# A change to a kernel

A Trainium2 kernel in raw Bass. Each change is traced through the code before it is run; then its result is given, and at the end why.

## The inputs

From the reference program:

~~~python
kernel_name = 'mk_lm_tower_d1_tok_ids1024_r4_c0cdb6'
~~~

The reference program's inputs, by name, type and shape:

~~~text
x: int32 [4, 1024]
L0_tok_coeff_weight: float32 [50257, 4]
L0_tok_base_embed_weight: float32 [4, 256]
L0_tok_lang_bias: float32 [4, 256]
L0_attn_Wv: float32 [256, 256]
L0_attn_bv: float32 [256]
L0_attn_Wo: float32 [256, 256]
L0_attn_bo: float32 [256]
L0_ffn_moe_router: float32 [256, 8]
L0_ffn_moe_w13: float32 [8, 256, 1024]
L0_ffn_moe_w2: float32 [8, 512, 256]
~~~

## The kernel

This version passes the check below. Parts that the changes do not touch are left out, as marked.

~~~python
import math
from contextlib import ExitStack
import concourse.bass as bass
from concourse import mybir
F32 = mybir.dt.float32
BF16 = mybir.dt.bfloat16
F16 = mybir.dt.float16
I32 = mybir.dt.int32
U32 = mybir.dt.uint32
ALU = mybir.AluOpType
ACT = mybir.ActivationFunctionType
X = mybir.AxisListType.X
ds = bass.ds
P = 128
NBATCH, S, D = 4, 1024, 256
T = NBATCH * S
NT = T // P
KT = S // P
H = 16
DK = D // H
NB = 4
NA = NB + 1
E, FF = 8, 512
PART = 32
NSPLIT = 6
HG = H // 4
XR0 = 64
XC0 = XR0 + NA
XROWS = XC0 + NB
QROWS = XROWS + NA * NA
ONE_PAIR = 0x3F803F80
NJ = D // DK
NR = S // NJ
ETILES = 2 * T // P + E
ECOLS = ETILES + 2
USUAL = ETILES - 4
SAFE = 40.0
XW = D + 2
DE = D + E
# ... lines 40 to 42 left out
XBUF = 4
WIDE, BUFS, RING = 3, 2, 4
EARLY = 3
GROUPS = NBATCH * HG
GITEMS = 4 * 2 * KT
GQUADS = GITEMS // 4
ITEMS = GROUPS * GITEMS
# ... lines 50 to 55 stand in the diff
class Carve:
    def __init__(self, room):
        self.room, self.at = room, 0
    def __call__(self, name, shape, dt=F32):
        size = 2 if dt in (BF16, F16) else 4
        n = math.prod(shape[1:])
        words = -(-n * size // 4)
        view = self.room[0:shape[0], self.at:self.at + words]
        self.at += -(-words // 8) * 8
        assert self.at <= self.room.shape[1], (name, self.at, self.room.shape)
        if dt != F32:
            view = view.bitcast(dt)
        if n * size % 4:
            view = view[:, 0:n]
        if len(shape) > 2:
            names = "abcdef"[0:len(shape) - 1]
            view = view.rearrange(f"p ({' '.join(names)}) -> p {' '.join(names)}", **dict(zip(names[1:], shape[2:])))
        return view
class Chain:
    def __init__(self, eng, sem):
        self.eng, self.sem, self.n = eng, sem, 0
    def __call__(self, instruction):
        self.n += 1
        instruction.then_inc(self.sem, 1)
        self.eng.wait_ge(self.sem, self.n)
def attention(g, ins, out, sem, tmp, early, late, initial):
    PS, w13, w2 = g.PS, ins["w13"], ins["w2"]
# ... lines 83 to 91 left out
    kn, kr = early("kn", [XC0, NA, H]), early("kr", [XC0, H * PART])
    xtok = late("xtok", [P, KT, QROWS])
    ak_one, ak_rep = late("ak_one", [P, KT, PART], BF16), late("ak_rep", [P, KT, 4, PART], BF16)
# ... lines 95 to 102 stand in the diff
    const_ready, gathered = sem("const_ready"), [sem(f"gathered{b}") for b in range(NBATCH)]
    kr_ready, kq_in, kr_copied, kr_saved = sem("kr_ready"), sem("kq_in"), sem("kr_copied"), sem("kr_saved")
    dve_out, pe_step, va_zeroed, xq_set = sem("w_dve_out"), sem("w_pe_step"), sem("va_zeroed"), sem("xq_set")
    submax, exped, xtok_ready, va_ready = sem("submax"), sem("exped"), sem("xtok_ready"), sem("va_ready")
    ak_ready, xT_mm, xT_copied = sem("ak_ready"), sem("xT_mm"), sem("xT_copied")
    ak_mm, ak_copied, xq_copied = sem("ak_mm"), sem("ak_copied"), sem("xq_copied")
# ... lines 109 to 118 stand in the diff
    h1s, xn, rows = tmp("h1s", [P, 2, 2, DE]), tmp("xn", [P, 2, D]), tmp("rows", [P, 2, 2, XW], I32)
    rows_h, rows_f = rows[:].bitcast(F16), rows[:].bitcast(F32)
    top, top_i, top_f = tmp("top", [P, 2, 8]), tmp("top_i", [P, 2, 8], U32), tmp("top_f", [P, 2, 2])
    picked, chosen = tmp("picked", [P, 4, E]), tmp("chosen", [P, 2, E], BF16)
    run = tmp("run", [P, 2, 2, E])
    place, prod = tmp("place", [P, 2, E]), tmp("prod", [P, 2, 2 * E])
    pos, pos_i = tmp("pos", [P, 4]), tmp("pos_i", [P, 2, 4], I32)
    stats, var, seed = tmp("stats", [P, 2, 6]), tmp("var_h", [P, 2]), tmp("seed", [P, 2], I32)
# ... lines 127 to 133 stand in the diff
    apart, apart_j, apart_i = tmp("apart", [P, NT, E]), tmp("apart_j", [P, NT]), tmp("apart_i", [P, 4], I32)
    apart_f, near, near_p, flags = tmp("apart_f", [P, 4]), tmp("near", [P, NT]), tmp("near_p", [P, 1]), tmp("flags", [1, 2])
    table_s, table_f = tmp("table_s", [P, P], I32), tmp("table_f", [P, P])
# ... lines 137 to 142 stand in the diff
    folded, fold_read, rden_step = sem("folded"), sem("fold_read"), sem("rden_step")
    blk_zeroed, z_turned, z_placed = sem("blk_zeroed"), sem("z_turned"), sem("z_placed")
    heads_ready = sem("heads_ready")
    h_mm, h_copied, chosen_ready = sem("h_mm"), sem("h_copied"), sem("chosen_ready")
    rank_mm, rank_read, pos_ready = sem("rank_mm"), sem("rank_read"), sem("pos_ready")
    gap_ready, gap_done, rows_ready = sem("gap_ready"), sem("gap_done"), sem("rows_ready")
    h_stored, x_stored = [sem("h_stored0"), sem("h_stored1")], [sem("x_stored0"), sem("x_stored1")]
    noted, dve_step = [sem("noted0"), sem("noted1")], sem("p_dve_step")
    w_in, w_hi, w_lo = [sem(f"w_in{k}") for k in range(WB)], sem("w_hi"), sem("w_lo")
    wo_in, blank_in, ex_in = sem("wo_in"), sem("blank_in"), sem("ex_in")
    router_mm, router_copied = sem("router_mm"), sem("router_copied")
# ... lines 154 to 160 stand in the diff
    for e in range(E):
        for c in range(2):
            pieces.append((w13[e, P * c:P * c + P, :], g.w13_p[:, 0, c, e, :], g.w13_p[:, 1, c, e, :]))
# ... lines 164 to 166 left out
    BESIDE = W13 + EARLY
    def raw(n):
        piece = w_raw[:, n % WB, :]
        return piece if n < W13 else piece.rearrange("p (c d) -> p c d", c=4)
# ... lines 171 to 179 left out
    def tile_of(grp, kk):
        return KT * (grp // HG) + 2 * (grp % HG) + kk
    def sync(sp):
        out_rows = out[0:T].rearrange("(t p) d -> p t d", p=P)
        x_rows = g.xrows.rearrange("(t p) d -> p t d", p=P)
        def load(n):
            if n >= WB:
                sp.wait_ge(w_lo, n - WB + 1)
            sp.dma_start(raw(n), pieces[n][0]).then_inc(w_in[n % WB], 16)
        def store_h(grp):
            t = tile_of(grp, 0)
            sp.wait_ge(h_copied, 2 * grp + 2)
            sp.dma_start(out_rows[:, t:t + 2], h1s[:, grp % 2, :, 0:D]).then_inc(h_stored[grp % 2], 16)
        def store_x(grp):
            t = tile_of(grp, 0)
            sp.wait_ge(rows_ready, grp + 1)
            sp.dma_start(x_rows[:, t:t + 2], rows[:, grp % 2]).then_inc(x_stored[grp % 2], 16)
        def weights_and_keys():
            sp.dma_start(g.xi[:], ins["x_t"]).then_inc(x_in, 16)
            sp.dma_start(base_s[:], ins["bases"]).then_inc(small_in, 16)
            sp.dma_start(lb_s[:], ins["lbias"]).then_inc(small_in, 16)
            for n in range(NB):
                sp.dma_start(cst_s[n:n + 1, :], ins["lbias"][2:3, :]).then_inc(small_in, 16)
            sp.dma_start(bv_s[:], ins["bv_col"]).then_inc(small_in, 16)
            sp.dma_start(wvT_s[:], ins["wvT"].rearrange("(c p) e -> p c e", p=P)).then_inc(wv_in, 16)
            sp.dma_start(g.rt_s[:], ins["router"].rearrange("(c p) e -> p c e", p=P)).then_inc(later_in, 16)
            sp.dma_start(g.bo_col[:], ins["bo_col"]).then_inc(later_in, 16)
            sp.dma_start(g.bo_s[:], ins["bo"]).then_inc(later_in, 16)
# ... lines 208 to 223 left out
        for grp in range(GROUPS):
# ... lines 225 to 247 left out
    def tensor(pe):
# ... lines 249 to 286 left out
        def fold(grp):
            pe.wait_ge(acc_copied, grp + 1)
            pe.wait_ge(u_read, min(2 * grp + 4, 2 * GROUPS))
            if grp >= 1:
                pe.wait_ge(rank_read, grp)
            if initial and grp == 0:
                pe.wait_ge(consts_ready, 1)
                pe.wait_ge(pair_copied, KT)
            batch = preparing(grp, 1)
            if batch is not None:
                pe.wait_ge(xT_copied, 2 * batch + 2)
            batch = preparing(grp, 2)
            if batch is not None:
                pe.wait_ge(own_read, batch + 1)
            for i in range(4):
                last = pe.matmul(PS[:, UB, 64 * i:64 * i + 64], acc_s[:, P * i:P * i + P],
                                 g.fold_sel[:], start=True, stop=True)
            last.then_inc(folded, 1)
        def turn(grp):
            pe.wait_ge(fold_read, grp + 1)
            for kk in range(2):
                last = pe.transpose(PS[0:NR, UB, ZT + P * kk:ZT + P * kk + P],
                                    z[:, grp % 2, 2 * kk:2 * kk + 2].rearrange("p h j n -> p (h j n)"), g.ident[:])
            last.then_inc(z_turned, 1)
        def tile_rows(grp, kk):
            t = tile_of(grp, kk)
            if initial and grp == 0:
                pe.wait_ge(ex_in, 16)
                pe.wait_ge(heads_ready, 1)
                pe.wait_ge(router_copied, 5)
            if initial and grp == HG:
                pe.wait_ge(heads_in, 16 * (NBATCH - 1))
            if kk == 0:
                pe.wait_ge(z_placed, grp + 1)
            else:
# ... lines 322 to 327 stand in the diff
            batch = preparing(grp + 1, 1)
            if batch is not None:
                pe.wait_ge(xT_copied, 2 * batch + 1)
            batch = preparing(grp + 1, 2)
            if batch is not None:
                pe.wait_ge(xq_copied, batch + 1)
            if initial and grp + 1 == GROUPS - HG:
                pe.wait_ge(flag_set, 1)
            pick = chosen[:].rearrange("p t e -> p (t e)")
            pe.matmul(PS[:, UB, TRI:TRI + 2 * E], g.tri_b[:], pick, start=True, stop=True)
            pe.matmul(PS[:, UB, TOT:TOT + 2 * E], g.ones_b[:], pick, start=True, stop=True).then_inc(rank_mm, 1)
# ... lines 339 to 423 left out
        def after(quad):
            grp, at = quad // GQUADS, quad % GQUADS
# ... lines 426 to 457 left out
            if at == 15 and preparing(grp, 1):
                pe.wait_ge(rank_read, grp)
                turn_tokens(preparing(grp, 1), 1, UB)
            if at == 15 and preparing(grp, 2):
                pe.wait_ge(rank_read, grp)
# ... lines 463 to 482 left out
                quad += 1
        while quad < ITEMS // 4:
# ... lines 485 to 499 stand in the diff
            pool.tensor_tensor(pieces[n][2], raw(n), pieces[n][1], ALU.subtract).then_inc(w_lo, 1)
        def note(grp):
            pool.wait_ge(pos_ready, grp + 1)
            for k in range(2):
                for kk in range(2):
                    pool.indirect_dma_start(g.slots, bass.IndirectOffsetOnAxis(
                        pos_i[:, grp % 2, 2 * k + kk:2 * k + kk + 1].bitcast(U32), 0),
                        g.pair_no[:, tile_of(grp, kk), k:k + 1], None,
                        bounds_check=TROWS * P - 1, oob_is_err=True).then_inc(noted[grp % 2], 16)
# ... lines 509 to 517 left out
        def constants():
# ... lines 519 to 538 left out
            pool.sem_inc(consts_ready, 1)
# ... lines 540 to 551 left out
        pool.memset(z_blk[:], 0.0).then_inc(blk_zeroed, 1)
# ... lines 553 to 556 left out
        for grp in range(GROUPS):
            if preparing(grp, 2) is not None:
                values(preparing(grp, 2))
            if initial and grp == GROUPS - HG:
                pool.wait_ge(krb_ready, NBATCH)
            for n in pieces_of(grp):
                pool.wait_ge(w_in[n % WB], 16 * (n // WB + 1))
                pool.tensor_copy(pieces[n][1], raw(n)).then_inc(w_hi, 1)
                low(n)
            if grp >= 1:
# ... lines 567 to 581 stand in the diff
        def gap_exp(grp):
            act.wait_ge(gap_ready, grp + 1)
            act.activation(gap[:, grp % 2, 1, :], gap[:, grp % 2, 0, :], ACT.Exp).then_inc(gap_done, 1)
        def high(n):
            act.wait_ge(w_in[n % WB], 16 * (n // WB + 1))
            act.copy(pieces[n][1], raw(n)).then_inc(w_hi, 1)
        def exponents(batch):
            act.wait_ge(submax, batch + 1)
            act.activation(g.cw[:, KT * batch:KT * batch + KT], g.cw[:, KT * batch:KT * batch + KT], ACT.Exp).then_inc(exped, 1)
        def first_tokens():
# ... lines 592 to 594 left out
            for half in range(2):
                act.wait_ge(xT_mm, half + 1)
                act.copy(g.xT[XR0:QROWS, 512 * half:512 * half + 512], PS[XR0:QROWS, half, :]).then_inc(xT_copied, 1)
            act.wait_ge(ak_mm, 1)
            act.wait_ge(xq_set, 1)
            act.copy(g.xq[0:32, 0:S].rearrange("p (j r) -> p j r", j=NJ),
                     PS[0:32, 2, :].bitcast(BF16).rearrange("p (r j) -> p j r", j=NJ)).then_inc(xq_copied, 1)
            act.copy(g.ak[:, 0:S], PS[:, 2, :].bitcast(BF16)).then_inc(ak_copied, 1)
        if initial:
            first_tokens()
        for u in range(UNITS):
# ... lines 606 to 608 left out
            n, buf, at = len(unit_items(u)), WIDE * (u % BUFS), WIDE * (u % RING)
            act.activation(prob[:, at:at + n, :].rearrange("p n q -> p (n q)"),
                           PS[:, buf:buf + n, :].rearrange("p c q -> p (c q)"), ACT.Exp).then_inc(exp_done, 1)
            if u in gap_units:
                gap_exp(gap_units[u])
            if u in token_units:
                exponents(token_units[u])
# ... lines 616 to 624 stand in the diff
            n = 2 * grp + half
            dve.wait_ge(u_mm, n + 1)
            dve.tensor_copy(u1[:], PS[:, UB, :]).then_inc(u_step, 1)
            dve.wait_ge(u_step, 2 * n + 1)
            dve.scalar_tensor_tensor(ures[:], u1[:], g.part_c[:, 0:1], PS[:, UB, :], ALU.mult, ALU.add).then_inc(u_read, 1)
            dve.wait_ge(u_read, n + 1)
            dve.tensor_copy(u2[:], ures[:]).then_inc(u_step, 1)
# ... lines 632 to 634 left out
            dve.scalar_tensor_tensor(qf[:, grp % 2, 512 * half:512 * half + 512], u2[:], g.part_c[:, 1:2], ures[:],
                                     ALU.mult, ALU.add).then_inc(qf_ready, 1)
            dve.wait_ge(qf_ready, n + 1)
        def fold_out(grp):
            dve.wait_ge(folded, grp + 1)
            sums = PS[:, UB, 0:256].rearrange("p (i s r) -> p i s r", i=4, s=8)
            dve.reciprocal(rden[:], sums[:, :, :, NB]).then_inc(rden_step, 1)
            dve.wait_ge(rden_step, grp + 1)
            for c in range(2):
                sums = PS[:, UB, 0:256].rearrange("p (i c s r) -> p c s i r", i=4, c=2, s=4)
                last = dve.tensor_tensor(z[:, grp % 2, :, 4 * c:4 * c + 4, :], sums[:, c, :, :, 0:NB],
                                         rden[:].rearrange("p i (c s) -> p c s i", c=2)[:, c].unsqueeze(3).to_broadcast([P, 4, 4, NB]),
                                         ALU.mult)
            last.then_inc(fold_read, 1)
        def place_blocks(grp):
            dve.wait_ge(z_turned, grp + 1)
            for i in range(2):
                src = PS[32 * i:32 * i + 32, UB, ZT:ZT + 2 * P].rearrange("p (k q r) -> p k q r", k=2, q=2)
                for jp in range(2):
                    r = NR * i + 32 * jp
                    last = dve.tensor_copy(z_blk[r:r + 32, grp % 2, :, NR * i:NR * i + NR], src[:, :, jp, :])
            last.then_inc(z_placed, 1)
        def copy_rows(grp, kk):
# ... lines 658 to 664 stand in the diff
            for kk in range(2):
                last = dve.max(top[:, kk, :], logit[:, kk, :])
            link(last)
            for kk in range(2):
                last = dve.max_index(top_i[:, kk, :], top[:, kk, :], logit[:, kk, :])
            link(last)
            link(dve.tensor_copy(top_f[:], top_i[:, :, 0:2].rearrange("p t k -> p k t")))
            link(dve.tensor_tensor(picked[:], g.iota_e.unsqueeze(1).to_broadcast([P, 4, E]),
                                   top_f[:].rearrange("p k t -> p (k t)").unsqueeze(2).to_broadcast([P, 4, E]), ALU.is_equal))
            dve.tensor_tensor(chosen[:], picked[:, 0:2, :], picked[:, 2:4, :], ALU.add).then_inc(chosen_ready, 1)
        def normalise(grp):
# ... lines 676 to 687 left out
            for scale in (1.0, 0.25, 0.0625):
                link(dve.scalar_tensor_tensor(t1[:], y[:], scale, y[:], ALU.mult, ALU.mult))
                link(dve.tensor_tensor(t1[:], t1[:], var[:], ALU.mult))
                link(dve.scalar_tensor_tensor(y[:], t1[:], -3.0, y[:], ALU.add, ALU.mult))
            dve.tensor_tensor(spread[:], top[:, :, 1], top[:, :, 0], ALU.subtract)
# ... lines 693 to 698 stand in the diff
                dve.wait_ge(x_stored[grp % 2], 16 * (grp // 2))
            for kk in range(2):
                last = dve.tensor_scalar(xn[:, kk, :], h[:, kk, :], rstd[:, kk:kk + 1], mean[:, kk:kk + 1], ALU.mult, ALU.add)
# ... lines 702 to 707 stand in the diff
            link(dve.tensor_scalar(even[:], gap[:, grp % 2, 1, :], 1.0, None, ALU.add))
            link(dve.reciprocal(w[:, :, 0], even[:]))
            dve.scalar_tensor_tensor(w[:, :, 1], gap[:, grp % 2, 1, :], -1.0, w[:, :, 0], ALU.add, ALU.mult).then_inc(rows_ready, 1)
        def rank_read_out(grp):
            now, then = run[:, grp % 2], run[:, (grp + 1) % 2]
            dve.wait_ge(rank_mm, grp + 1)
            link(dve.tensor_tensor(now[:, 1, :], now[:, 0, :], PS[:, UB, TOT:TOT + E], ALU.add))
            dve.tensor_tensor(then[:, 0, :], now[:, 1, :], PS[:, UB, TOT + E:TOT + 2 * E], ALU.add)
            dve.tensor_tensor(place[:].rearrange("p t e -> p (t e)"), PS[:, UB, TRI:TRI + 2 * E],
                              now.rearrange("p t e -> p (t e)"), ALU.add).then_inc(rank_read, 1)
        def places_out(grp):
            dve.wait_ge(rank_read, grp + 1)
            link(dve.tensor_tensor(prod[:], picked[:].rearrange("p (k t) e -> p k (t e)", k=2),
                                   place[:].rearrange("p t e -> p (t e)").unsqueeze(1).to_broadcast([P, 2, 2 * E]), ALU.mult))
            link(dve.reduce_sum(pos[:], prod[:].rearrange("p k (t e) -> p (k t) e", e=E), X))
            if grp >= 2:
                dve.wait_ge(noted[grp % 2], 64 * (grp // 2))
            dve.tensor_copy(pos_i[:, grp % 2, :], pos[:]).then_inc(pos_ready, 1)
            dve.wait_ge(pos_ready, grp + 1)
            t = tile_of(grp, 0)
            dve.tensor_tensor(apart[:, t:t + 2, :], picked[:, 2:4, :], picked[:, 0:2, :], ALU.subtract)
            link(dve.tensor_scalar(apart_i[:], pos_i[:, grp % 2, :], 7, SLOTS - 1, ALU.logical_shift_right, ALU.bitwise_and))
            link(dve.tensor_copy(apart_f[:], apart_i[:]))
            link(dve.tensor_tensor(apart_j[:, t:t + 2], apart_f[:, 2:4], apart_f[:, 0:2], ALU.subtract))
        def tiles_out():
            count = run[:, GROUPS % 2, 0, :]
            link(dve.tensor_tensor(ahead[:], count, g.expert_base[:], ALU.subtract))
            link(dve.tensor_scalar(count_i[:], ahead[:], float(P - 1), None, ALU.add))
            link(dve.tensor_scalar(count_i[:], count_i[:], 7, None, ALU.logical_shift_right))
            link(dve.tensor_copy(tiles[:], count_i[:]))
            src = tiles
# ... lines 739 to 743 left out
            dve.tensor_scalar(first[0][:, 0:E - 1], first[3][:, 1:E], g.row_no[:], None, ALU.is_le)
            link(dve.tensor_scalar(tiles[:], tiles[:], float(SLOTS), None, ALU.min))
            link(dve.tensor_scalar(ahead[:, 0:E - 1], tiles[:, 0:E - 1], -1.0, float(SLOTS), ALU.mult, ALU.add))
# ... lines 747 to 762 stand in the diff
            link(dve.tensor_tensor(near[:], near[:], apart_j[:], ALU.add))
            link(dve.tensor_tensor(near[:], near[:], near[:], ALU.mult))
            link(dve.tensor_scalar(near[:], near[:], 1.0, None, ALU.is_le))
            dve.reduce_sum(near_p[:], near[:], X).then_inc(near_ready, 1)
        def tokens_shifted(batch):
            cw = g.cw[:, KT * batch:KT * batch + KT]
            dve.wait_ge(gathered[batch], 16 * KT)
            link(dve.tensor_reduce(tmax[:], cw, X, ALU.max))
            dve.tensor_tensor(cw, cw, tmax[:].unsqueeze(2).to_broadcast([P, KT, NB]), ALU.subtract).then_inc(submax, 1)
# ... lines 772 to 783 left out
        def tokens_normal(batch):
# ... lines 785 to 795 left out
            dve.tensor_tensor(xtok[:, :, XROWS:QROWS].rearrange("p t (n m) -> p t n m", n=NA),
                              xa.unsqueeze(3).to_broadcast([P, KT, NA, NA]),
                              xa.unsqueeze(2).to_broadcast([P, KT, NA, NA]), ALU.mult).then_inc(xtok_ready, 1)
# ... lines 799 to 955 left out
        for grp in range(GROUPS):
# ... lines 957 to 1006 left out
                tokens_out(preparing(grp, 1), 0)
            if preparing(grp, 2):
# ... lines 1009 to 1042 stand in the diff
    part, rest = tmp("rm_part", [H, 2, 512], BF16), tmp("rm_rest", [H, 2, 512])
    u_s, rmax = tmp("u_s", [P, HG, 4, P]), tmp("rmax", [P, NT, H])
    kr = tmp("rm_kr", [XC0, H * PART])
    kr_back = sem("rm_kr_back")
    zeroed, replicated, u_mm, u_copied = sem("rm_zeroed"), sem("rm_replicated"), sem("rm_u_mm"), sem("rm_u_copied")
    tile_in, scored, maxed, negated = sem("rm_tile_in"), sem("rm_scored"), sem("rm_maxed"), sem("rm_negated")
    turned, taken = sem("rm_turned"), sem("rm_taken")
    def sync(sp):
        sp.wait_ge(zeroed, 2)
        for k in range(4):
            sp.dma_start(xTr[32 * k:32 * k + NA, :], g.xT[XR0:XC0, 0:T]).then_inc(replicated, 16)
        sp.dma_start(kr[XR0:XC0, :], g.kr_rows).then_inc(kr_back, 16)
        sp.wait_ge(replicated, 64)
        sp.wait_ge(kr_back, 16)
    def vector(dve):
        dve.sem_inc(u_copied, FREE)
        dve.sem_inc(maxed, FREE)
        dve.memset(xTr[:], 0.0).then_inc(zeroed, 1)
        dve.memset(u_s[:], 0.0).then_inc(zeroed, 1)
        dve.wait_ge(zeroed, 2)
        with dve.Fori(0, NBATCH) as b:
            with dve.Fori(0, KT) as q:
                t = b * KT + q
                dve.wait_ge(u_mm, t + FREE)
                dve.tensor_copy(xtile[XR0:XC0, 0, :], g.xT[XR0:XC0, ds(t * P, P)]).then_inc(tile_in, 1)
# ... lines 1068 to 1073 left out
                for h in range(H):
                    dve.wait_ge(scored, t * H + h + 1 + FREE)
                    m = 2 + 2 * (h % 2)
                    dve.tensor_reduce(rmax[:, ds(t, 1), h], PS[:, m:m + 2, :].rearrange("p b k -> p (b k)").unsqueeze(1), X, ALU.max).then_inc(maxed, 1)
        dve.wait_ge(maxed, NT * H + FREE)
        dve.tensor_scalar(rmax[:], rmax[:], -1.0, None, ALU.mult).then_inc(negated, 1)
        link = Chain(dve, taken)
# ... lines 1081 to 1094 left out
    def tensor(pe):
        pe.sem_inc(u_mm, FREE)
        pe.sem_inc(scored, FREE)
# ... lines 1098 to 1117 left out
        for n in range(8):
            for i in range(4):
# ... lines 1120 to 1126 stand in the diff
    xs = xs_w[:].bitcast(F16)
    act_s, hid = spare("act_s", [P, FF]), spare("hid", [P, FF])
    halves, hidT = tmp("halves", [P, XBUF, 2, FF], BF16), tmp("hidT", [P, XBUF, 8, P], BF16)
    y_s, weight = tmp("y_s", [P, XBUF, D]), tmp("weight", [P, 2])
    xs_in, hT_in = [sem(f"xs_in{k}") for k in range(XBUF)], [sem(f"hT_in{k}") for k in range(XBUF)]
    y_out = [sem("y_out0"), sem("y_out1")]
# ... lines 1133 to 1144 stand in the diff
        with eng.If(more < 1):
            body(USUAL // XBUF - 1, True)
        with eng.If(more > 0):
# ... lines 1148 to 1150 left out
    def sync(sp):
        def turn_x(k, round_):
            sp.wait_ge(xs_in[k], 16 * round_ + 16)
            sp.sem_inc(sp_step, 1)
            sp.dma_start_transpose(xsT[:, k], xs[:, k, 0:4 * P]).then_inc(xT_in[k], 16)
        def turn_hidden(k, j):
            sp.wait_ge(split_step, j + 1)
            sp.sem_inc(sp_step, 1)
            sp.dma_start_transpose(hidT[:, k, 0:4], halves[:, k, 0]).then_inc(hT_in[k], 16)
            sp.wait_ge(hid_split, j + 1)
            sp.sem_inc(sp_step, 1)
# ... lines 1162 to 1170 left out
    def gpsimd(pool):
        def gather(j):
            pool.indirect_dma_start(xs_w[:, j % XBUF, :], None, g.xrows,
                                    bass.IndirectOffsetOnAxis(g.idx_tok[:, j:j + 1].bitcast(U32), 0),
                                    bounds_check=T - 1, oob_is_err=False).then_inc(xs_in[j % XBUF], 16)
        pool.sem_inc(y_free, XBUF + 1)
# ... lines 1177 to 1182 stand in the diff
                pool.sem_inc(y_free, 1)
            if m >= 1 and apart == 1:
                pool.wait_ge(y_out[(m - 1) % 2], 16 * ((m - 1) // 2 + 1))
            pool.wait_ge(y_copied, m + 1 + FREE)
            pool.indirect_dma_start(out, bass.IndirectOffsetOnAxis(g.idx_tok[:, m:m + 1].bitcast(U32), 0),
                                    y_s[:, m % XBUF, :], None, bounds_check=T + 2 * P - 1, oob_is_err=True,
                                    compute_op=ALU.add).then_inc(y_out[m % 2], 16)
        def run(tiles, apart):
            for j in range(XBUF, tiles):
                pool.wait_ge(weighed, j - XBUF + 1)
                pool.wait_ge(up_mm, j - XBUF + 1)
                gather(j)
                if j >= XBUF + 3:
                    scatter(j - XBUF - 3, apart)
            for m in range(tiles - XBUF - 3, tiles):
# ... lines 1198 to 1203 stand in the diff
        with pool.If(more < 1):
            run(USUAL, 2)
    def tensor(pe):
# ... lines 1207 to 1227 left out
        def body(i, last):
            for k in range(XBUF):
# ... lines 1230 to 1232 left out
                if not last or k == 0:
                    coming = expert(j + 3)
                    pe.wait_ge(xT_in[nk], 16 * (i + (k + 3) // XBUF) + 16)
# ... lines 1236 to 1245 stand in the diff
            act.wait_ge(up_mm, j + 1)
            act.wait_ge(hid_ready, j + FREE)
            act.activation(act_s[:], PS[:, up_bank(k), :], ACT.Silu).then_inc(silu_done, 1)
        def copy_y(k, j):
            act.wait_ge(y_mm, j + 1)
            act.wait_ge(y_free, j + 2)
            act.copy(y_s[:, k, :], PS[:, YB[k % 2], 0:D]).then_inc(y_copied, 1)
        act.sem_inc(y_copied, FREE)
# ... lines 1254 to 1262 left out
    def vector(dve):
        def hidden(k, j, round_):
            pair = xs_w[:, k, D:XW].bitcast(F32)
            dve.wait_ge(xT_in[k], 16 * round_ + 16)
            dve.tensor_scalar(weight[:, k % 2:k % 2 + 1], g.second[:, ds(j, 1) if not isinstance(j, int) else slice(j, j + 1)],
                              pair[:, 1:2], pair[:, 0:1], ALU.mult, ALU.add).then_inc(weighed, 1)
            dve.wait_ge(weighed, j + 1)
# ... lines 1270 to 1274 left out
            dve.wait_ge(split_step, j + 1)
            dve.tensor_tensor(halves[:, k, 1], hid[:], halves[:, k, 0], ALU.subtract).then_inc(hid_split, 1)
# ... lines 1277 to 1283 stand in the diff
def tower(nc, ins, out):
    with ExitStack() as whole:
# ... lines 1286 to 1288 left out
        def sem(name):
            if name not in made:
                made[name] = whole.enter_context(nc.semaphore(name))
            return made[name]
        g = Parts()
        g.PS = whole.enter_context(nc.psum_tensor("PS", [P, 8, 512], F32))
# ... lines 1295 to 1298 left out
        g.ident = held("ident", [P, P])
# ... lines 1300 to 1302 left out
        g.ones = held("ones", [P, P])
        g.iota_i, g.iota_r = held("iota_i", [P, P], I32), held("iota_r", [P, P])
        g.spare_row, g.blank = held("spare_row", [P, ECOLS]), held("blank", [P, P], I32)
        g.pair_no, g.expert_base = held("pair_no", [P, NT, 2], I32), held("expert_base", [P, E])
        g.iota_p = held("iota_p", [P, 1], I32)
        g.part_r, g.part_c, g.row_no = held("part_r", [P, 1]), held("part_c", [P, 2]), held("row_no", [P, 1])
        g.flag, g.more, g.warm = held("flag", [1, 1], I32), held("more", [1, 1], I32), held("warm", [1, 1])
        g.idx_tok, g.second = held("idx_tok", [P, ECOLS], I32), held("second", [P, ECOLS])
        g.tile_expert = held("tile_expert", [1, ECOLS + 1], I32)
# ... lines 1312 to 1314 left out
        g.pair, g.resid = held("pair", [P, KT, DE]), held("resid", [XROWS, DE])
        g.xT = held("xT", [QROWS, T])
# ... lines 1317 to 1326 left out
        room = held("room", [P, ROOM])
        met = sem("met")
        early = w13_room[:, 0:E - 1].rearrange("p e f -> p (e f)")
        late = w13_room[:, E - 1:E].rearrange("p e f -> p (e f)")
# ... lines 1331 to 1354 stand in the diff
                    if program is not None:
                        program(eng)
        def clear(pool):
            for s in used:
                pool.sem_clear(s)
# ... lines 1360 to 1378 stand in the diff
    from concourse import mybir as mb
    from concourse.bass_utils import run_bass_kernel_spmd as run
# ... lines 1381 to 1398 left out
    ins = {name: nc.dram_tensor(name, a.shape, mb.dt.from_np(a.dtype), kind="ExternalInput").ap()
# ... lines 1400 to 1404 left out
~~~

## The check

Each version is built for the chip and then run in the instruction-level simulator with its race detector on. The run must end, and the outputs must be finite and agree with the reference within bounds. A version can fail by a data race, a semaphore race, a deadlock, NaN or inf, wrong values, a read of memory that it has not written, or a refusal by the build. The simulator fills memory that was never written with NaN and refuses most reads of bytes that still belong to an earlier tile.

## Change 1, to the kernel above

~~~diff
--- before.py
+++ after.py
@@ -50,6 +50,7 @@
 UNITS = -(-ITEMS // WIDE)
 EPS = 1e-5
 ROOM = 11000
+EXPERTS_ROOM = 7200
 TINY = 1e-30
 class Parts:
     pass
@@ -95,8 +96,7 @@
     quad, a_res = late("quad", [P, KT, NB, NB]), late("a_res", [P, 2, KT, NA])
     tmax, csum, tvar, tseed = late("tmax", [P, KT]), late("csum", [P, KT]), late("tvar", [P, KT]), late("tseed", [P, KT], I32)
     trstd, tt = late("trstd", [P, KT]), late("tt", [P, KT])
-    kq, own, shift_p = late("kq", [QROWS, H]), tmp("own", [H, 3, NBATCH]), tmp("shift_p", [H, NBATCH], BF16)
-    all_own, worst = tmp("all_own", [H, 1]), tmp("worst", [1, 2])
+    kq = late("kq", [QROWS, H])
     z_c, xa = xtok[:, :, XC0:XROWS], xtok[:, :, XR0:XC0]
     pool_step = sem("a_pool_step")
     x_in, small_in, wv_in, later_in = sem("x_in"), sem("small_in"), sem("wv_in"), sem("later_in")
@@ -109,10 +109,14 @@
     own_mm, own_read, krb_ready = sem("own_mm"), sem("own_read"), sem("krb_ready")
     consts_ready, heads_in = sem("consts_ready"), sem("heads_in")
     all_ready, all_mm, flag_set = sem("all_ready"), sem("all_mm"), sem("flag_set")
-    rc, bo_wide, m_blk = tmp("rc", [P, 2, E]), tmp("bo_wide", [P, 2, H]), tmp("m_blk", [P, 2, 2, 2, NJ, NB])
     u1, u2 = tmp("u1", [P, 512], BF16), tmp("u2", [P, 512], BF16)
-    ures = tmp("ures", [P, 512])
+    ures, rc = tmp("ures", [P, 512]), tmp("rc", [P, 2, E])
+    first_rows = tmp.room[:, 0:XBUF * XW]
+    assert tmp.at >= XBUF * XW
     qf = tmp("qf", [P, 2, S], BF16)
+    bo_wide, m_blk = tmp("bo_wide", [P, 2, H]), tmp("m_blk", [P, 2, 2, 2, NJ, NB])
+    own, shift_p = tmp("own", [H, 3, NBATCH]), tmp("shift_p", [H, NBATCH], BF16)
+    all_own, worst = tmp("all_own", [H, 1]), tmp("worst", [1, 2])
     prob = g.ring.rearrange("p (n q) -> p n q", n=RING * WIDE)
     acc_s, rden = tmp("acc_s", [P, 512]), tmp("rden", [P, 4, 8])
     z, z_blk = tmp("z", [P, 2, 4, NJ // 2, NB]), tmp("z_blk", [P, 2, 2, P])
@@ -127,7 +131,6 @@
     mean, spread, y, t1 = tmp("mean", [P, 2]), tmp("spread", [P, 2]), tmp("y", [P, 2]), tmp("t1_h", [P, 2])
     rstd, gap, even = tmp("rstd_h", [P, 2]), tmp("gap", [P, 2, 2, 2]), tmp("even", [P, 2])
     WB = 3
-    w_raw = tmp("w_raw", [P, WB, 2 * FF])
     count_i, tiles = tmp("count_i", [P, E], I32), tmp("tiles", [P, E])
     first = [tmp(f"first{i}", [P, E]) for i in range(4)]
     ahead, over, row = tmp("ahead", [P, E]), tmp("over", [P, 1]), tmp("row", [P, 1], I32)
@@ -137,6 +140,12 @@
     slot_i, second_i = tmp("slot_i", [P, ECOLS], I32), tmp("second_i", [P, ECOLS], I32)
     te_f = qf[0:1].rearrange("p g q -> p (g q)").bitcast(F32)[:, 0:(E - 1) * ECOLS].rearrange("p (e t) -> p e t", e=E - 1)
     te_sum = tmp("te_sum", [1, ECOLS + 1])
+    late_no, at_tile = tmp("late_no", [P, 2, 2]), tmp("at_tile", [P, 4])
+    at_row, at_row_i = tmp("at_row", [P, 4]), tmp("at_row_i", [P, 4], I32)
+    tmp.at = max(tmp.at, EXPERTS_ROOM)
+    w_raw = tmp("w_raw", [P, WB, 2 * FF])
+    row_hot = acc_s[:].rearrange("p (k r) -> p k r", k=4)
+    tile_hot = z_blk[:].rearrange("p g k r -> p (g k r)")[:, 0:4 * ECOLS].rearrange("p (k t) -> p k t", k=4)
     u_mm, u_read, u_step, qf_ready = sem("u_mm"), sem("u_read"), sem("u_step"), sem("qf_ready")
     scores_ready, exp_done, summed = sem("scores_ready"), sem("exp_done"), sem("a_summed")
     acc_copied = sem("acc_copied")
@@ -154,7 +163,10 @@
     blk_ready, pair_mm, pair_copied = sem("blk_ready"), sem("pair_mm"), sem("pair_copied")
     near_ready, near_mm = sem("near_ready"), sem("near_mm")
     row_ready, table_in, table_copied, table_turned = sem("row_ready"), sem("table_in"), sem("table_copied"), sem("table_turned")
+    scaled, halved, hot_ready = sem("scaled"), sem("halved"), sem("hot_ready")
+    idx_ready, flags_ready, zeroed = sem("idx_ready"), sem("flags_ready"), sem("zeroed")
     ACC, UB = 6, 7
+    LAST = GROUPS - 1
     BC, BCT, PROD, M5T, KMOV, MMASK = range(1, 7)
     ZT, TRI, TOT = 256, 288, 288 + 2 * E
     pieces = []
@@ -322,6 +334,21 @@
                 pe.wait_ge(h_copied, 2 * grp + 1)
             pe.matmul(PS[:, UB, 0:DE], g.xT[0:XROWS, P * t:P * t + P], g.resid[:], start=True, stop=False)
             pe.matmul(PS[:, UB, 0:DE], z_blk[:, grp % 2, kk, :], g.pair[:, t % KT, :], start=False, stop=True).then_inc(h_mm, 1)
+        def last_residuals():
+            for kk in range(2):
+                t = tile_of(LAST, kk)
+                pe.matmul(PS[:, kk, 0:DE], g.xT[0:XROWS, P * t:P * t + P], g.resid[:], start=True, stop=False)
+        def last_rows():
+            pe.wait_ge(z_placed, LAST + 1)
+            for kk in range(2):
+                t = tile_of(LAST, kk)
+                pe.matmul(PS[:, kk, 0:DE], z_blk[:, LAST % 2, kk, :], g.pair[:, t % KT, :], start=False, stop=True).then_inc(h_mm, 1)
+        def slot_table():
+            pe.wait_ge(hot_ready, 1)
+            for k in range(4):
+                pe.matmul(PS[:, 0, 0:ECOLS], row_hot[:, k, :], tile_hot[:, k, :], start=k == 0, stop=False)
+            pe.wait_ge(table_copied, 1)
+            pe.matmul(PS[:, 0, 0:ECOLS], table_f[:], g.ident[:, 0:ECOLS], start=False, stop=True).then_inc(table_turned, 1)
         def rank(grp):
             pe.wait_ge(chosen_ready, grp + 1)
             pe.wait_ge(u_read, min(2 * grp + 6, 2 * GROUPS))
@@ -485,15 +512,14 @@
             sums(quad)
             after(quad)
             quad += 1
-        fold(GROUPS - 1)
-        turn(GROUPS - 1)
-        tile_rows(GROUPS - 1, 0)
-        tile_rows(GROUPS - 1, 1)
-        rank(GROUPS - 1)
+        last_residuals()
+        fold(LAST)
+        turn(LAST)
+        last_rows()
+        rank(LAST)
+        slot_table()
         pe.wait_ge(near_ready, 1)
-        pe.matmul(PS[0:1, 1, 0:1], near_p[:], g.ones[:, 0:1], start=True, stop=True).then_inc(near_mm, 1)
-        pe.wait_ge(table_copied, 1)
-        pe.transpose(PS[:, 0, 0:P], table_f[:], g.ident[:]).then_inc(table_turned, 1)
+        pe.matmul(PS[0:1, 5, 0:1], near_p[:], g.ones[:, 0:1], start=True, stop=True).then_inc(near_mm, 1)
     def gpsimd(pool):
         def low(n):
             pool.wait_ge(w_hi, n + 1)
@@ -567,15 +593,20 @@
                 note(grp - 1)
         for n in range(BESIDE, BESIDE + WB):
             low(n)
-        note(GROUPS - 1)
-        for n in range(BESIDE + WB, len(pieces)):
-            low(n)
         pool.wait_ge(row_ready, 1)
         for k in range(2):
-            pool.wait_ge(noted[k], 64 * (GROUPS // 2))
+            pool.wait_ge(noted[k], 64 * ((GROUPS - k) // 2))
         pool.indirect_dma_start(table_s[:], None, g.table,
                                 bass.IndirectOffsetOnAxis(row[:].bitcast(U32), 0),
                                 bounds_check=TROWS - 1, oob_is_err=True).then_inc(table_in, 16)
+        pool.wait_ge(idx_ready, 1)
+        for k in range(2):
+            pool.wait_ge(h_stored[k], 16 * (GROUPS // 2))
+            pool.wait_ge(x_stored[k], 16 * (GROUPS // 2))
+    def lows_left(pool):
+        for n in range(BESIDE + WB, len(pieces)):
+            pool.wait_ge(w_hi, n + 1)
+            pool.tensor_tensor(pieces[n][2], raw(n), pieces[n][1], ALU.subtract).then_inc(w_lo, 1)
     def scalar(act):
         token_units = {(GITEMS * HG * (batch - 1) + 4 * 12) // WIDE: batch for batch in range(1, NBATCH)} if initial else {}
         gap_units = {(GITEMS * (grp + 2) + 4 * 9) // WIDE: grp for grp in range(GROUPS - 2)}
@@ -616,9 +647,18 @@
         gap_exp(GROUPS - 2)
         act.wait_ge(summed, ITEMS // 4)
         act.wait_ge(w_hi, BESIDE)
-        for n in range(BESIDE, len(pieces)):
+        for n in range(BESIDE, BESIDE + WB):
             high(n)
-        gap_exp(GROUPS - 1)
+        act.wait_ge(scaled, 1)
+        for kk in range(2):
+            last = act.activation(xn[:, kk, :], h1s[:, LAST % 2, kk, 0:D], ACT.Identity, bias=mean[:, kk:kk + 1], scale=rstd[:, kk:kk + 1])
+        last.then_inc(halved, 1)
+        act.wait_ge(halved, 1)
+        act.copy(rows_h[:, LAST % 2, :, 0:D], xn[:]).then_inc(halved, 1)
+        gap_exp(LAST)
+        act.activation(g.warm[0:1, 0:1], g.ident[0:1, 0:1], ACT.Silu)
+        for n in range(BESIDE + WB, len(pieces)):
+            high(n)
     def vector(dve):
         link = Chain(dve, dve_step)
         def query_features(grp, half):
@@ -658,7 +698,7 @@
             dve.wait_ge(h_mm, 2 * grp + kk + 1)
             if kk == 0 and grp >= 2:
                 dve.wait_ge(h_stored[grp % 2], 16 * (grp // 2))
-            dve.tensor_copy(h1s[:, grp % 2, kk, :], PS[:, UB, 0:DE]).then_inc(h_copied, 1)
+            dve.tensor_copy(h1s[:, grp % 2, kk, :], PS[:, kk if grp == LAST else UB, 0:DE]).then_inc(h_copied, 1)
         def choose(grp):
             logit = h1s[:, grp % 2, :, D:DE]
             dve.wait_ge(h_copied, 2 * grp + 2)
@@ -693,6 +733,8 @@
             link(dve.tensor_scalar(rstd[:], y[:], -0.125, None, ALU.mult))
             dve.tensor_tensor(gap[:, grp % 2, 0, :], spread[:], rstd[:], ALU.mult).then_inc(gap_ready, 1)
             link(dve.scalar_tensor_tensor(mean[:], mean[:], -0.5, rstd[:], ALU.mult, ALU.mult))
+            if grp == LAST:
+                dve.sem_inc(scaled, 1)
         def normal_rows(grp):
             h = h1s[:, grp % 2, :, 0:D]
             if grp >= 2:
@@ -702,6 +744,25 @@
             link(last)
             link(dve.tensor_copy(rows_h[:, grp % 2, :, 0:D], xn[:]))
             dve.tensor_tensor(rows_h[:, grp % 2, :, D:2 * D], xn[:], rows_h[:, grp % 2, :, 0:D], ALU.subtract)
+        def last_rows():
+            dve.wait_ge(halved, 2)
+            dve.tensor_tensor(rows_h[:, LAST % 2, :, D:2 * D], xn[:], rows_h[:, LAST % 2, :, 0:D], ALU.subtract)
+        def last_slots():
+            link(dve.tensor_scalar(at_row_i[:], pos_i[:, LAST % 2, :], P - 1, None, ALU.bitwise_and))
+            dve.tensor_copy(at_row[:], at_row_i[:])
+            firsts = prod[:].rearrange("p k (t e) -> p (k t) e", e=E)
+            link(dve.tensor_tensor(firsts, picked[:], first[3][:].unsqueeze(1).to_broadcast([P, 4, E]), ALU.mult))
+            link(dve.reduce_sum(at_tile[:], firsts, X))
+            link(dve.tensor_tensor(at_tile[:], at_tile[:], apart_f[:], ALU.add))
+            for k in range(4):
+                dve.tensor_scalar(row_hot[:, k, :], g.iota_r[:], at_row[:, k:k + 1], None, ALU.is_equal)
+                hot = dve.tensor_scalar(tile_hot[:, k, :], g.iota_r[:, 0:ECOLS], at_tile[:, k:k + 1],
+                                        late_no[:, k // 2, k % 2:k % 2 + 1], ALU.is_equal, ALU.mult)
+            hot.then_inc(hot_ready, 1)
+        def rows_cleared():
+            t = tile_of(LAST, 0)
+            dve.tensor_scalar(late_no[:], g.pair_no[:, t:t + 2, :].rearrange("p t k -> p k t"), float(-4 * T), None, ALU.add)
+            dve.memset(first_rows, 0.0).then_inc(zeroed, 1)
         def weigh(grp):
             dve.wait_ge(gap_done, grp + 1)
             w = rows_f[:, grp % 2, :, D:XW]
@@ -747,16 +808,23 @@
             link(dve.tensor_tensor(ahead[:, 0:E - 1], ahead[:, 0:E - 1], first[0][:, 0:E - 1], ALU.mult))
             link(dve.reduce_sum(over[:], ahead[:, 0:E - 1], X))
             dve.tensor_tensor(row[:], over[:], g.row_no[:], ALU.add).then_inc(row_ready, 1)
-        def flags_out():
+        def experts_of_tiles():
             link(dve.tensor_tensor(te_f[:], g.iota_r[0:1, 0:ECOLS].unsqueeze(1).to_broadcast([1, E - 1, ECOLS]),
                                    first[3][0:1, 1:E].unsqueeze(2).to_broadcast([1, E - 1, ECOLS]), ALU.is_ge))
             link(dve.tensor_reduce(te_sum[:, 1:ECOLS + 1], te_f[:].rearrange("p e t -> p t e"), X, ALU.add))
-            dve.tensor_copy(g.tile_expert[:, 1:ECOLS + 1], te_sum[:, 1:ECOLS + 1])
             dve.tensor_copy(g.tile_expert[:, 0:1], te_sum[:, 1:2])
+            dve.tensor_copy(g.tile_expert[:, 1:ECOLS + 1], te_sum[:, 1:ECOLS + 1]).then_inc(flags_ready, 1)
+        def flags_out():
             dve.wait_ge(near_mm, 1)
             link(dve.tensor_scalar(flags[:, 0:1], first[2][0:1, E - 1:E], float(USUAL), None, ALU.is_gt))
-            link(dve.tensor_tensor(flags[:, 1:2], flags[:, 0:1], PS[0:1, 1, 0:1], ALU.add))
-            dve.tensor_scalar(g.more[:], flags[:, 1:2], 1.0, None, ALU.min)
+            link(dve.tensor_tensor(flags[:, 1:2], flags[:, 0:1], PS[0:1, 5, 0:1], ALU.add))
+            dve.tensor_scalar(g.more[:], flags[:, 1:2], 1.0, None, ALU.min).then_inc(flags_ready, 1)
+        def slots_out():
+            dve.wait_ge(table_turned, 1)
+            link(dve.tensor_tensor(slot_i[:], PS[:, 0, 0:ECOLS], g.spare_row[:], ALU.min))
+            dve.tensor_scalar(g.idx_tok[:], slot_i[:], 1, None, ALU.logical_shift_right).then_inc(idx_ready, 1)
+            link(dve.tensor_scalar(second_i[:], slot_i[:], 1, None, ALU.bitwise_and))
+            dve.tensor_copy(g.second[:], second_i[:])
         def near_out():
             link(dve.tensor_tensor(apart[:], apart[:], first[3][:].unsqueeze(1).to_broadcast([P, NT, E]), ALU.mult))
             link(dve.reduce_sum(near[:], apart[:], X))
@@ -1009,34 +1077,33 @@
                 keys_out(preparing(grp, 2))
             if initial and grp == GROUPS - HG:
                 flag_out()
+            if grp == LAST:
+                rows_cleared()
             if grp >= 1:
                 rank_read_out(grp - 1)
             dve.wait_ge(summed, GQUADS * (grp + 1))
             dve.tensor_scalar(acc_s[:], PS[:, ACC, :], TINY, None, ALU.add).then_inc(acc_copied, 1)
-        last = GROUPS - 1
-        places_out(last - 1)
-        fold_out(last)
-        place_blocks(last)
-        copy_rows(last, 0)
-        copy_rows(last, 1)
-        choose(last)
-        weigh(last - 1)
-        rank_read_out(last)
-        places_out(last)
+        places_out(LAST - 1)
+        fold_out(LAST)
+        place_blocks(LAST)
+        copy_rows(LAST, 0)
+        copy_rows(LAST, 1)
+        choose(LAST)
+        weigh(LAST - 1)
+        rank_read_out(LAST)
         tiles_out()
-        normalise(last)
-        normal_rows(last)
-        weigh(last)
+        normalise(LAST)
+        places_out(LAST)
+        last_rows()
+        weigh(LAST)
+        last_slots()
+        dve.wait_ge(table_in, 16)
+        dve.tensor_copy(table_f[:], table_s[:]).then_inc(table_copied, 1)
+        experts_of_tiles()
+        slots_out()
         near_out()
         flags_out()
-        dve.wait_ge(table_in, 16)
-        dve.tensor_copy(table_f[:], table_s[:]).then_inc(table_copied, 1)
-        dve.wait_ge(table_turned, 1)
-        link(dve.tensor_tensor(slot_i[:], PS[:, 0, 0:ECOLS], g.spare_row[:], ALU.min))
-        dve.tensor_scalar(g.idx_tok[:], slot_i[:], 1, None, ALU.logical_shift_right)
-        link(dve.tensor_scalar(second_i[:], slot_i[:], 1, None, ALU.bitwise_and))
-        link(dve.tensor_copy(g.second[:], second_i[:]))
-    return sync, gpsimd, vector, scalar, tensor
+    return sync, gpsimd, lows_left, vector, scalar, tensor
 def row_maxima(g, sem, tmp):
     PS = g.PS
     xTr, xtile = tmp("xTr", [P, T]), tmp("xtile", [XROWS, 2, P])
@@ -1120,7 +1187,7 @@
                 last = pe.transpose(PS[0:H, n, P * i:P * i + P], rmax[:, 4 * n + i, :], g.ident[:])
             last.then_inc(turned, 1)
     return sync, vector, tensor
-def experts(g, out, sem, tmp):
+def experts(g, out, sem, tmp, lows_left):
     PS = g.PS
     spare = Carve(g.shared[:, E * 4 * D:])
     xs_w, xsT = tmp("xs", [P, XBUF, XW], I32), tmp("xsT", [P, XBUF, 4, P], F16)
@@ -1133,12 +1200,14 @@
     zeroed, up_mm, sp_step = sem("zeroed"), sem("up_mm"), sem("sp_step")
     silu_done, hid_ready, split_step, hid_split = sem("silu_done"), sem("hid_ready"), sem("split_step"), sem("hid_split")
     y_mm, y_copied, y_free = sem("y_mm"), sem("y_copied"), sem("y_free")
-    weighed = sem("weighed")
+    weighed, w_lo, flags_ready = sem("weighed"), sem("w_lo"), sem("flags_ready")
+    assert tmp.at <= EXPERTS_ROOM
     xT_in = [sem(f"xT_in{k}") for k in range(XBUF)]
     YB = (6, 7)
     def up_bank(k):
         return 1 + 2 * (k % 2)
     def steps(eng, body):
+        eng.wait_ge(flags_ready, 2)
         more = eng.value_load(g.more[0:1, 0:1], min_val=0, max_val=1)
         with eng.Fori(0, USUAL // XBUF - 1) as i:
             body(i, False)
@@ -1177,6 +1246,7 @@
         pool.wait_ge(zeroed, 1)
         for j in range(XBUF):
             gather(j)
+        lows_left(pool)
         def scatter(m, apart):
             if m >= 2:
                 pool.wait_ge(y_out[m % 2], 16 * (m // 2))
@@ -1198,6 +1268,7 @@
                 scatter(m, apart)
             for k in range(2):
                 pool.wait_ge(y_out[k], 16 * (tiles // 2))
+        pool.wait_ge(flags_ready, 2)
         more = pool.value_load(g.more[0:1, 0:1], min_val=0, max_val=1)
         with pool.If(more > 0):
             run(ETILES, 1)
@@ -1236,10 +1307,13 @@
                 down(k, j, now)
                 if not last or k == 0:
                     up(nk, j + 3, coming)
+        pe.wait_ge(flags_ready, 1)
+        pe.wait_ge(w_lo, 2 * E)
         for j in range(3):
             e = expert(j)
             pe.wait_ge(xT_in[j], 16)
             up(j, j, e)
+        pe.wait_ge(w_lo, 3 * E)
         steps(pe, body)
     def scalar(act):
         def silu(k, j):
@@ -1277,7 +1351,6 @@
         def body(i, last):
             for k in range(XBUF):
                 hidden(k, i * XBUF + k, i)
-        dve.memset(xs_w[:].bitcast(F32), 0.0).then_inc(zeroed, 1)
         dve.sem_inc(hid_ready, FREE)
         steps(dve, body)
     return sync, gpsimd, vector, scalar, tensor
@@ -1331,24 +1404,23 @@
         by_software = ["noted0", "noted1", "table_in", "y_out0", "y_out1"] + [f"xs_in{k}" for k in range(XBUF)]
         def sem_again(name):
             return sem(name + "_again" if name in by_software else name)
-        sp_a, pool_a, dve_a, act_a, pe_a = attention(g, ins, out, sem, Carve(room[:]), Carve(early), Carve(late), True)
-        with nc.Block() as block:
-            block.sync(sp_a)
-            block.gpsimd(pool_a)
-            block.vector(dve_a)
-            block.scalar(act_a)
-            block.tensor(pe_a)
-        sp_e, pool_e, dve_e, act_e, pe_e = experts(g, out, sem, Carve(room[:]))
+        def both(first, second):
+            def program(eng):
+                first(eng)
+                second(eng)
+            return program
+        sp_a, pool_a, lows_a, dve_a, act_a, pe_a = attention(g, ins, out, sem, Carve(room[:]), Carve(early), Carve(late), True)
+        sp_e, pool_e, dve_e, act_e, pe_e = experts(g, out, sem, Carve(room[:]), lows_a)
         used = [made[name] for name in made if name != "met" and name not in by_software and not name.startswith("gathered")]
         sp_r, dve_r, pe_r = row_maxima(g, sem, Carve(room[:]))
-        sp_b, pool_b, dve_b, act_b, pe_b = attention(g, ins, out, sem_again, Carve(room[:]), Carve(early), Carve(late), False)
-        sp_f, pool_f, dve_f, act_f, pe_f = experts(g, out, sem_again, Carve(room[:]))
+        sp_b, pool_b, lows_b, dve_b, act_b, pe_b = attention(g, ins, out, sem_again, Carve(room[:]), Carve(early), Carve(late), False)
+        sp_f, pool_f, dve_f, act_f, pe_f = experts(g, out, sem_again, Carve(room[:]), lows_b)
         def meet(eng, n):
             eng.drain().then_inc(met, 1)
             eng.wait_ge(met, 5 * n)
         def again(eng, run, *programs):
+            run(eng)
             needed = eng.value_load(g.flag[0:1, 0:1], min_val=0, max_val=1)
-            run(eng)
             with eng.If(needed > 0):
                 for n, program in enumerate(programs):
                     meet(eng, n + 1)
@@ -1360,19 +1432,19 @@
         with nc.Block() as block:
             @block.sync
             def _(sp):
-                again(sp, sp_e, None, sp_r, sp_b, sp_f)
+                again(sp, both(sp_a, sp_e), None, sp_r, both(sp_b, sp_f))
             @block.gpsimd
             def _(pool):
-                again(pool, pool_e, clear, None, pool_b, pool_f)
+                again(pool, both(pool_a, pool_e), clear, None, both(pool_b, pool_f))
             @block.vector
             def _(dve):
-                again(dve, dve_e, None, dve_r, dve_b, dve_f)
+                again(dve, both(dve_a, dve_e), None, dve_r, both(dve_b, dve_f))
             @block.scalar
             def _(act):
-                again(act, act_e, None, None, act_b, act_f)
+                again(act, both(act_a, act_e), None, None, both(act_b, act_f))
             @block.tensor
             def _(pe):
-                again(pe, pe_e, None, pe_r, pe_b, pe_f)
+                again(pe, both(pe_a, pe_e), None, pe_r, both(pe_b, pe_f))
 def kernel(**inputs):
     import numpy as np
     import concourse.bacc as bacc
~~~

### Trace

1. Hunks in order.
 - EXPERTS_ROOM = 7200 is added. `own`, `shift_p`, `bo_wide`, `m_blk` move behind `qf`, and `rc` moves after `ures`.
 - `first_rows` aliases room[0:1032]. `w_raw` moves behind 7200.
 - `late_no`, `at_tile`, `at_row`, `at_row_i` are new. `row_hot` aliases `acc_s` and `tile_hot` aliases `z_blk`.
 - New semaphores are `scaled`, `halved`, `hot_ready`, `idx_ready`, `flags_ready`.
 - PE: `last_residuals` and `last_rows` use banks 0 and 1, `slot_table` bank 0, `near_mm` bank 5.
 - Pool: `note(GROUPS - 1)` is removed, `noted` counts change, `lows_left` is split off.
 - ACT: it takes over the last normalisation, part of `rows_h`.
 - DVE: the tail is reordered, with `last_rows`, `last_slots`, `rows_cleared`, `experts_of_tiles` and `slots_out`.
 - Experts: waits on `flags_ready` and `w_lo`; the memset of xs leaves.
 - `tower`: the two blocks become one, with no block boundary between attention and experts.

2. Space. GROUPS = 16, ECOLS = 74, XW = 258. Visible `tmp` words: u1 256, u2 256, ures 512, rc 16 give 1040, which is at least 1032. `qf` ends at 2064, `z_blk` at 3960, `h1s` at 5016, `rows` at 6560, and the small tiles through `at_row_i` at about 7776. `w_raw` adds 3072, giving 10848, or 43392 bytes of 44000 per partition. Lines 83 to 91 might carve more, so the total rests on unseen lines. Experts: xs 1032, xsT 1024, halves 2048, hidT 2048, y_s 1024, weight 8, sum 7184, within 7200. `w_raw` is therefore disjoint from the experts' tiles, as `lows_left` after the gathers requires.

3. Does a gather overwrite live attention data? The gather waits for `idx_ready`, set by `slots_out`, then for `h_stored` and `x_stored` at 16 * 8. Room[0:1032] holds u1, u2, ures and part of rc. `rows_cleared` zeroes it in iteration 15 and increments `zeroed`; `pool.wait_ge(zeroed, 1)` precedes the gather. `query_features` ends in a wait on `qf_ready`, so u1 and ures are done on DVE. xsT falls on `qf` and `te_f`, and `te_f` is consumed before `slots_out` under linked waits. That closes.

4. `noted` counts. Notes now run for groups 0 to 14: noted[0] gets eight groups (512), noted[1] seven (448). The new wait `64 * ((GROUPS - k) // 2)` gives 512 and 448. `places_out(15)` waits for 64 * 7 = 448. Exact.

5. `slot_table` arithmetic. `matmul(table_f, ident[:, 0:74])` gives table_f[n, m], the former transpose. The one-hot products add `pair_no - 4T` at (pos & 127, first + slot). `picked`, `apart_f` and `late_no` all run in (k t) order. The result is `pair_no` if the blank value is 4T = 16384; that line is left out. `tile_hot` overwrites `z_blk` only after `h_mm` was waited by `copy_rows`; `row_hot` overwrites `acc_s` after `folded`.

6. PSUM. `last_residuals` writes banks 0 and 1 after the last `sums`, whose operand `prob` comes from the last exps, so those banks have been read. `slot_table` reuses bank 0 after `chosen_ready`, which follows `h_copied` 32. Bank 5 is free of `up_bank` values 1 and 3. No collision.

7. The reordered DVE tail. Old order: `rank_read_out(last)`, `places_out(last)`, `tiles_out()`. The middle call opens with `dve.wait_ge(rank_read, grp + 1)`. New order: `rank_read_out(LAST)`, then `tiles_out()` at once. For grp = 15, `now` = run[:, 1], `then` = run[:, 0]. The second instruction, `dve.tensor_tensor(then[:, 0, :], ...)`, writes run[:, 0, 0] with no link. The third writes `place` and increments `rank_read` to 16. Nothing waits on it there. `tiles_out` starts with `count = run[:, GROUPS % 2, 0, :]`, which is run[:, 0, 0], and `link(dve.tensor_tensor(ahead[:], count, ...))` reads it. The only Chain wait in between is on the first instruction, taken before the write. Can issue order serve instead? The Trainium skill's Vector engine page says the drain does not make a same-engine read after write safe and that a semaphore is treated as needed. It also reports that one intervening op removed the stale read on silicon, which is a measurement; a race detector needs the wait, and this kernel puts a wait on every comparable read. This is an unordered write and read of run[:, 0, 0] on every run.

8. The last rows. The old `normal_rows(15)` held `dve.wait_ge(x_stored[grp % 2], 16 * (grp // 2))`, that is x_stored[1] >= 112, before rows[:, 1] was overwritten. The new path is `act.wait_ge(scaled, 1)`, two activations into `xn`, a wait on `halved`, then `act.copy(rows_h[:, LAST % 2, :, 0:D], xn[:])`. `scaled` follows from `normalise(LAST)` on DVE, whose printed lines have no wait on `x_stored`. `last_rows` and `weigh(LAST)` write the same half with no such wait either. Does something else order `store_x(13)`, a DMA reading rows[:, 1]? The pool's wait on `x_stored` comes only after `idx_ready`, later than these writes; `normal_rows(14)` waits for x_stored[0], the other half. The ordering that a kernel author has for a DMA is its completion semaphore, as the Trainium skill's DMA page states. Lines 676 to 687 of `normalise` are unseen, but the wait that governed `rows` is visibly the removed one. A second unordered pair, likely.

9. Other new accesses. `h1s` half 1 keeps its wait in `copy_rows`. ACT reads `mean` and `rstd` after linked writes and `sem_inc(scaled, 1)`. `g.second` is written after `idx_ready` but read only on DVE, with linked instructions of `near_out` between. `g.more` is read after `flags_ready` 2, and PE reads `tile_expert` after 1. These close.

10. No cycle of waits is visible: `hot_ready`, `table_copied`, `table_turned`, `idx_ready`, `near_ready` and `flags_ready` advance in the order in which DVE and PE issue them. The forecast is a data race, first at the read of `count` in `tiles_out`, which the removed wait covered, with the overwrite of rows[:, 1] against `store_x(13)` beside it. The first is a missing wait on printed lines, the second likely one too; values would mostly come out right, so the race detector is the likely first report.

Verdict before the run: it fails with a data race (chance of passing: 10 in 100).

### Result

The version failed with a data race.

~~~text
RaceCondition: Single-core race (core 0)
READ(room) without proper synchronization with prior op WRITE(room) which is DVE instruction #1237, but this READ is only synchronized with DVE instructions through #1236.
Prior Instruction I-7056 : DVE TensorTensor wait:S[p_dve_step]>=614 out=[dt.float32@room_set+6640:[[11000, 128], [1, 8]]] in=[dt.float32@room_set+6664:[[11000, 128], [1, 8]], dt.float32@PS_set+3896:[[4096, 128], [1, 8]]] op=AluOpType.add 
Current Instruction I-7058 : DVE TensorTensor out=[dt.float32@room_set+6872:[[11000, 128], [1, 8]]] in=[dt.float32@room_set+6640:[[11000, 128], [1, 8]], dt.float32@expert_base_set:[[8, 128], [1, 8]]] op=AluOpType.subtract  update:S[p_dve_step]++1
~~~

## Trying a fix

Step 7 found this fault. DVE write #1237, I-7056 at room+6640, is the `then[:, 0, :]` sum; I-7058 subtracts from it as `count`. The restored `rank_read` wait belongs in `tiles_out`, the reader. Step 8's rows[:, 1] pair gets its `x_stored` wait before the first overwrite, on ACT.

~~~diff
--- before.py
+++ after.py
@@ -655,4 +655,5 @@
         last.then_inc(halved, 1)
         act.wait_ge(halved, 1)
+        act.wait_ge(x_stored[LAST % 2], 16 * (LAST // 2))
         act.copy(rows_h[:, LAST % 2, :, 0:D], xn[:]).then_inc(halved, 1)
         gap_exp(LAST)
@@ -792,4 +793,5 @@
             link(dve.tensor_tensor(apart_j[:, t:t + 2], apart_f[:, 2:4], apart_f[:, 0:2], ALU.subtract))
         def tiles_out():
+            dve.wait_ge(rank_read, GROUPS)
             count = run[:, GROUPS % 2, 0, :]
             link(dve.tensor_tensor(ahead[:], count, g.expert_base[:], ALU.subtract))
~~~

The increment of `rank_read` to 16 sits on the DVE instruction after the write of `count`, so the wait covers it. `x_stored[1]` reaches 112 with `store_x(13)`, and `store_x(15)` can only follow ACT's wait through `halved` and `rows_ready`, so neither wait can close a cycle. No space changes. The risk left is a further hidden race in the merged block, where the experts reuse attention's room and banks. Chance of passing: 72 in 100.

The patched version passed the check.

The pass confirms that the reported race is gone and that no further fault showed in the check; the patched version was not run on a chip. The `rank_read` wait cures it and gives up nothing of the reordering. No run proves the need of the `x_stored` wait. It rules out an overlap of ACT's copy with `store_x(13)`, which reads the same half of `rows`. That this wait cannot close a cycle rests also on lines 225 to 247 of `sync`, which are left out and place the stores; the run ended, so it closed none there. It could also stand in `normalise`, before `dve.sem_inc(scaled, 1)`.

## Why change 1 failed

The rule comes from the message: a later read on the same engine needs a wait that covers the write, or an explicit drain between them. Before the change `places_out(last)` stood between the write and `tiles_out` and supplied it.

On a chip (not run) harm is unlikely: in the measured cases of the Trainium skill's Vector engine page one intervening DVE op removed the stale read, and the `place` instruction intervenes here. That is a measurement, not a guarantee.

The trace in hindsight. The forecast was right. Step 7 decided it.

Step 8's "A second unordered pair" is not confirmed, nor is step 10's repetition of it. The message names only the first pair, and the patched version has both waits, so neither shows whether the second was needed. The printed lines do not show what else orders that pair, if anything does.

Step 2's doubt about unseen carves is settled as far as `ahead`: its layout puts `run` at 6560 + 80 = 6640, and `ahead` at 6872, both as printed. Step 5 rested on a left-out blank value.

To carry over. When a call is moved past another on the same engine, list the wait it opened with and check whether the call now running earlier reads something only that wait ordered, especially a result whose completion is posted by a later instruction.
